# A change to a kernel

A Trainium2 kernel in Tile for eight cores. Each change is traced through the code before it is run; then its result is given, and at the end why.

## The inputs

From the reference program:

~~~python
kernel_name = 'mk_seq_postln_d1_jaxref_r4_035990'
~~~

The reference program's inputs, by name, type and shape, before any split over the cores:

~~~text
L0_attn_x: bfloat16 [16, 512, 256]
L0_attn_Wr: bfloat16 [256, 256]
L0_attn_Wk: bfloat16 [256, 256]
L0_attn_Wv: bfloat16 [256, 256]
L0_attn_Wo: bfloat16 [256, 256]
L0_attn_W1: bfloat16 [1024, 256]
L0_attn_b1: bfloat16 [1024]
L0_attn_W2: bfloat16 [256, 1024]
L0_attn_b2: bfloat16 [256]
L0_attn_ln1_g: bfloat16 [256]
L0_attn_ln1_b: bfloat16 [256]
L0_attn_ln2_g: bfloat16 [256]
L0_attn_ln2_b: bfloat16 [256]
L0_ffn_We: bfloat16 [8, 256, 256]
L0_ffn_be: bfloat16 [8, 256]
L0_ffn_Wg: bfloat16 [256, 8]
L0_ffn_bg: bfloat16 [8]
~~~

## The kernel

This version passes the check below.

~~~python
from concourse import bass, mybir
from concourse.masks import make_identity
F32 = mybir.dt.float32
BF16 = mybir.dt.bfloat16
F16 = mybir.dt.float16
U32 = mybir.dt.uint32
I32 = mybir.dt.int32
ALU = mybir.AluOpType
ACTF = mybir.ActivationFunctionType
PSUM = bass.MemoryType.PSUM
T = 512
D = 256
F = 1024
E = 8
RW = 26
HW = 34
OW = 24
SYNC = 1e-4
XS = 1.0 / 64
PAD = 64
EPS = 1e-5
DECAY = 0.9
def input_shard_spec():
    return {"L0_attn_x": (("core_a", "core_b", "hbm"), None, None)}
def kernel(tc, ins, outs):
    nc = tc.nc
    out = outs[0]
    x = ins["L0_attn_x"]
    def g(n):
        return ins["L0_attn_" + n]
    from contextlib import ExitStack
    with ExitStack() as es:
        cp = es.enter_context(tc.tile_pool(name="const", bufs=1))
        st = [es.enter_context(tc.tile_pool(name=f"s{s}", bufs=1)) for s in range(2)]
        pp = [es.enter_context(tc.tile_pool(name=f"ps{s}", bufs=4, space=PSUM)) for s in range(2)]
        def ps(s, shape=(128, 512), dt=F32):
            return pp[s].tile(list(shape), dt, tag="ps", name="ps")
        xtok = [st[s].tile([128, 4, D], BF16, name="xtok") for s in range(2)]
        nat = {n: cp.tile([128, 2, D], BF16, name="n" + n) for n in ("Wr", "Wk", "Wv", "Wo")}
        def ld_x(eng, s):
            eng.dma_start(out=xtok[s][:], in_=x[s].rearrange("(b p) d -> p b d", p=128))
        def ld_w(eng, n):
            eng.dma_start(out=nat[n][:], in_=g(n)[:, :].rearrange("(m p) d -> p m d", p=128))
        ld_x(nc.sync, 0)
        ld_w(nc.scalar, "Wr")
        ld_w(nc.gpsimd, "Wk")
        ld_w(nc.sync, "Wv")
        ld_x(nc.scalar, 1)
        ld_w(nc.sync, "Wo")
        nW1 = cp.tile([128, 8, D], BF16, name="nW1")
        nc.sync.dma_start(out=nW1[:], in_=g("W1")[:, :].rearrange("(m p) d -> p m d", p=128))
        nW2 = cp.tile([128, 2, F], BF16, name="nW2")
        nc.sync.dma_start(out=nW2[:], in_=g("W2")[:, :].rearrange("(m p) f -> p m f", p=128))
        We = cp.tile([128, 2, E, D], BF16, name="We")
        for k in range(2):
            nc.sync.dma_start(out=We[:, k], in_=ins["L0_ffn_We"][:, k * 128 : (k + 1) * 128, :].rearrange("e p o -> p e o"))
        Wg = cp.tile([128, 2, E], BF16, name="Wg")
        nc.sync.dma_start(out=Wg[:], in_=ins["L0_ffn_Wg"][:, :].rearrange("(k p) e -> p k e", p=128))
        be = cp.tile([8, D], BF16, name="be")
        nc.sync.dma_start(out=be[:], in_=ins["L0_ffn_be"][:, :])
        bg = cp.tile([1, E], BF16, name="bg")
        nc.sync.dma_start(out=bg[:], in_=ins["L0_ffn_bg"][:].unsqueeze(0))
        def colvec(src, n, name, scale=1.0):
            b = cp.tile([128, n], BF16, name=name + "b")
            nc.sync.dma_start(out=b[:], in_=src[:].rearrange("(k p) -> p k", p=128))
            f = cp.tile([128, n], F32, name=name)
            nc.gpsimd.tensor_scalar(out=f[:], in0=b[:], scalar1=scale, scalar2=0.0, op0=ALU.mult, op1=ALU.add)
            return f
        g1c = colvec(g("ln1_g"), 2, "g1c", XS)
        b1c = colvec(g("ln1_b"), 2, "b1c", XS)
        fb1 = colvec(g("b1"), 8, "fb1")
        fb2 = colvec(g("b2"), 2, "fb2")
        g2r = cp.tile([128, D], BF16, name="g2r")
        nc.sync.dma_start(out=g2r[:], in_=g("ln2_g")[:].partition_broadcast(128))
        b2r = cp.tile([128, D], BF16, name="b2r")
        nc.sync.dma_start(out=b2r[:], in_=g("ln2_b")[:].partition_broadcast(128))
        idb = cp.tile([128, 128], BF16, name="idb")
        make_identity(nc, idb[:])
        idf = cp.tile([128, 128], F32, name="idf")
        nc.gpsimd.tensor_copy(out=idf[:], in_=idb[:])
        ones1 = cp.tile([1, 128], BF16, name="ones1")
        nc.gpsimd.memset(ones1[:], 1.0)
        decay = cp.tile([128, T], F32, name="decay")
        nc.gpsimd.memset(decay[:], DECAY)
        EX = cp.tile([128, 128], BF16, name="EX")
        nc.gpsimd.tensor_scalar(out=EX[:], in0=idb[:], scalar1=1.0 / XS, scalar2=0.0, op0=ALU.mult, op1=ALU.add)
        epsc = cp.tile([128, 1], F32, name="epsc")
        nc.gpsimd.memset(epsc[:], EPS)
        onec = cp.tile([128, 1], F32, name="onec")
        nc.gpsimd.memset(onec[:], 1.0)
        iota = cp.tile([128, E], F32, name="iota")
        for e in range(E):
            nc.gpsimd.memset(iota[:, e : e + 1], float(e))
        sel = cp.tile([8, E, 128], BF16, name="sel")
        nc.gpsimd.tensor_copy(out=sel[:], in_=idb[0:8, 0:8].unsqueeze(2).to_broadcast([8, 8, 128]))
        xT = []
        WT = {}
        def evac(i, out, in_):
            if i % 2 == 0:
                nc.vector.tensor_copy(out=out, in_=in_)
            else:
                nc.scalar.copy(out=out, in_=in_)
        def tr_x(s):
            t = st[s].tile([128, 2, T], BF16, tag="xT", name="xT")
            p = ps(s, (128, 2, T), BF16)
            for k in range(2):
                for b in range(4):
                    nc.tensor.transpose(p[:, k, b * 128 : (b + 1) * 128], xtok[s][:, b, k * 128 : (k + 1) * 128], idb[:])
            for k in range(2):
                evac(k, t[:, k], p[:, k])
            xT.append(t)
        def tr_w(n, s, dt=BF16):
            t = cp.tile([128, 2, D], dt, name="T" + n)
            p = ps(s, (128, 2, D), BF16)
            for k in range(2):
                for m in range(2):
                    nc.tensor.transpose(p[:, k, m * 128 : (m + 1) * 128], nat[n][:, m, k * 128 : (k + 1) * 128], idb[:])
            evac(s, t[:], p[:])
            WT[n] = t
        def drive_tile(s, m, L, tag):
            X = st[s].tile([128, m, (T + PAD) // L, L], F32, tag=tag, name="X")
            nc.gpsimd.memset(X[:, :, 0 : PAD // L, :], 0.0)
            return X
        def drive1(s):
            X = drive_tile(s, 6, 32, "bigA")
            for i, n in enumerate(("Wr", "Wk", "Wv")):
                for m in range(2):
                    p = ps(s)
                    for k in range(2):
                        nc.tensor.matmul(p[:], lhsT=WT[n][:, k, m * 128 : (m + 1) * 128], rhs=xT[s][:, k, :], start=(k == 0), stop=(k == 1))
                    evac(m, X[:, i * 2 + m, 2:, :], p[:].rearrange("p (c l) -> p c l", l=32))
            return X
        class Lif:
            def __init__(self, s, X, m, L, W, wtag, ph):
                self.s, self.X, self.m, self.L, self.W, self.C = s, X, m, L, W, T // L
                C_ = self.C
                self.Wt = st[s].tile([128, m, C_, L], F32, tag=wtag, name="W" + ph)
                self.v = st[s].tile([128, m, C_], F32, name="v" + ph)
                self.wt = st[s].tile([128, m, C_], F32, name="wt" + ph)
                self.v0 = st[s].tile([128, m, C_], F32, name="v0" + ph)
                self.ve = st[s].tile([128, m, C_ + 1], F32, name="ve" + ph)
                self.dm = st[s].tile([128, 1], F32, name="dm" + ph)
                nc.gpsimd.memset(self.ve[:, :, 0:1], 0.0)
            def drive(self, q):
                return self.X[:, :, q // self.L : q // self.L + self.C, q % self.L]
            def reset(self, out, w):
                nc.vector.scalar_tensor_tensor(out=out, in0=w, scalar=2.0, in1=w, op0=ALU.is_lt, op1=ALU.mult)
            def charge(self, out, v, x):
                nc.vector.scalar_tensor_tensor(out=out, in0=v, scalar=0.5, in1=x, op0=ALU.mult, op1=ALU.add)
            def run(self, j):
                W = self.W
                if j == 0:
                    return
                wp = self.drive(PAD - W) if j == 1 else (self.wt[:] if j <= W else self.Wt[:, :, :, j - 1 - W])
                v = self.v0 if j == W else self.v
                self.reset(v[:], wp)
                self.charge(self.wt[:] if j < W else self.Wt[:, :, :, j - W], v[:], self.drive(PAD - W + j))
            def border(self):
                self.reset(self.ve[:, :, 1:], self.Wt[:, :, :, self.L - 1])
            def check(self):
                self.border()
                nc.vector.tensor_tensor(out=self.v[:], in0=self.v0[:], in1=self.ve[:, :, 0 : self.C], op=ALU.subtract)
                nc.vector.tensor_reduce(out=self.dm[:], in_=self.v[:], op=ALU.max, axis=mybir.AxisListType.XY, apply_absolute_value=True)
            def repair(self):
                nc.vector.tensor_copy(out=self.v0[:], in_=self.ve[:, :, 0 : self.C])
                for j in range(self.L):
                    v = self.v0 if j == 0 else self.v
                    if j:
                        self.reset(v[:], self.Wt[:, :, :, j - 1])
                    self.charge(self.Wt[:, :, :, j], v[:], self.drive(PAD + j))
            def serial(self):
                L = self.L
                v = self.v[:, :, 0]
                for t in range(T):
                    w = self.Wt[:, :, t // L, t % L]
                    xt = self.X[:, :, (PAD + t) // L, t % L]
                    if t == 0:
                        nc.vector.tensor_copy(out=w, in_=xt)
                    else:
                        self.reset(v, self.Wt[:, :, (t - 1) // L, (t - 1) % L])
                        self.charge(w, v, xt)
        def bad(lifs, name):
            p = ps(0, (1, 2))
            for i, l in enumerate(lifs):
                nc.tensor.matmul(p[0:1, 0:1], lhsT=l.dm[:], rhs=onec[:], start=(i == 0), stop=(i == 1))
            f = cp.tile([1, 1], I32, name=name)
            nc.vector.tensor_scalar(out=f[:], in0=p[0:1, 0:1], scalar1=SYNC, scalar2=None, op0=ALU.is_gt)
            return nc.vector.value_load(f[0:1, 0:1])
        def still_bad(lifs, name):
            sq = cp.tile([128, 32], F32, tag="sq", name="sq")
            tr = cp.tile([128, 32], F32, tag="sqt", name="sqt")
            mf = cp.tile([128, 1], F32, tag="mf", name="mf")
            f = cp.tile([128, 1], I32, tag="fi", name=name)
            nc.vector.memset(sq[:], 0.0)
            nc.vector.tensor_tensor(out=sq[:, 0:1], in0=lifs[0].dm[:], in1=lifs[1].dm[:], op=ALU.max)
            nc.vector.transpose(out=tr[:], in_=sq[:])
            nc.vector.tensor_reduce(out=mf[:], in_=tr[:], op=ALU.max, axis=mybir.AxisListType.X)
            nc.vector.tensor_scalar(out=f[:], in0=mf[:], scalar1=SYNC, scalar2=None, op0=ALU.is_gt)
            v = [nc.vector.value_load(f[q * 32 : q * 32 + 1, 0:1]) for q in range(4)]
            return v[0] + v[1] + v[2] + v[3]
        def lif_phase(lifs, post, ph):
            for j in range(lifs[0].W + lifs[0].L):
                for l in lifs:
                    l.run(j)
            for l in lifs:
                l.check()
            flag = bad(lifs, "f" + ph)
            for l in lifs:
                post(l)
            with tc.If(flag != 0):
                for l in lifs:
                    l.repair()
                for l in lifs:
                    l.check()
                again = still_bad(lifs, "a" + ph)
                with tc.If(again != 0):
                    for l in lifs:
                        l.serial()
                for l in lifs:
                    post(l)
        def rstd_of(s, mv, tag, want_nm=True):
            n = mv.shape[1]
            sd = st[s].tile([128, n], F32, name="sd" + tag)
            nc.scalar.activation(out=sd[:], in_=mv[:, :, 1], func=ACTF.Sqrt, bias=epsc[:], scale=1.0)
            r = st[s].tile([128, n], F32, name="r" + tag)
            nc.vector.reciprocal(out=r[:], in_=sd[:])
            if not want_nm:
                return r, None
            nm = st[s].tile([128, n], F32, name="nm" + tag)
            nc.vector.scalar_tensor_tensor(out=nm[:], in0=mv[:, :, 0], scalar=-1.0, in1=r[:], op0=ALU.mult, op1=ALU.mult)
            return r, nm
        def stats(s, zs, tag):
            bs = st[s].tile([128, 4, 6], F32, name="bs" + tag)
            mv = st[s].tile([128, 4, 2], F32, name="mv" + tag)
            for b in range(4):
                nc.vector.bn_stats(out=bs[:, b], in_=zs[b])
                nc.vector.bn_aggr(out=mv[:, b], in_=bs[:, b])
            return mv
        def normalize(b, out, z, mv, r, nm):
            if b % 2:
                nc.scalar.activation(out=out, in_=z, func=ACTF.Identity, scale=r[:, b : b + 1], bias=nm[:, b : b + 1])
            else:
                nc.vector.tensor_scalar(out=out, in0=z, scalar1=mv[:, b, 0:1], scalar2=r[:, b : b + 1], op0=ALU.subtract, op1=ALU.mult)
        def zbanks(s):
            banks = [ps(s), ps(s)]
            return banks, [banks[b // 2][:, (b % 2) * D : (b % 2 + 1) * D] for b in range(4)]
        def add_T(zs, t, ident, first, last):
            for b in range(4):
                for k in range(2):
                    nc.tensor.matmul(
                        zs[b][:, k * 128 : (k + 1) * 128], lhsT=t[:, k, b * 128 : (b + 1) * 128], rhs=ident[:],
                        start=(first and b % 2 == 0 and k == 0), stop=(last and b % 2 == 1 and k == 1), skip_group_check=True,
                    )
        tr_x(0)
        tr_w("Wr", 0)
        tr_w("Wk", 1)
        tr_w("Wv", 0)
        X1 = [drive1(0)]
        tr_x(1)
        X1.append(drive1(1))
        tr_w("Wo", 0)
        W1T = cp.tile([128, 2, F], BF16, name="W1T")
        for k in range(2):
            p = ps(1, (128, F), BF16)
            for m in range(8):
                nc.tensor.transpose(p[:, m * 128 : (m + 1) * 128], nW1[:, m, k * 128 : (k + 1) * 128], idb[:])
            nc.scalar.copy(out=W1T[:, k, :], in_=p[:])
        W2T = cp.tile([128, 8, D], BF16, name="W2T")
        for h in range(2):
            p = ps(1, (128, 4, D), BF16)
            for f in range(4):
                for m in range(2):
                    ff = h * 4 + f
                    nc.tensor.transpose(p[:, f, m * 128 : (m + 1) * 128], nW2[:, m, ff * 128 : (ff + 1) * 128], idb[:])
            nc.scalar.copy(out=W2T[:, h * 4 : (h + 1) * 4, :], in_=p[:])
        xb, y = [], []
        for s in range(2):
            t = st[s].tile([128, 4, D], F32, name="xb")
            for b in range(4):
                nc.gpsimd.tensor_tensor(out=t[:, b], in0=xtok[s][:, b], in1=b2r[:], op=ALU.add)
            xb.append(t)
            y.append(st[s].tile([128, 2, T], F16, tag="y", name="y"))
        hk = [st[s].tile([128, 2, T], F32, tag="c8", name="hk") for s in range(2)]
        sk = [st[s].tile([128, T], BF16, name="sk") for s in range(2)]
        def post1(l):
            s = l.s
            fl = lambda m: l.Wt[:, m].rearrange("p c l -> p (c l)")
            kv, h = hk[s][:, 0], hk[s][:, 1]
            for k in range(2):
                nc.vector.tensor_scalar(out=sk[s][:], in0=fl(2 + k), scalar1=2.0, scalar2=None, op0=ALU.is_ge)
                nc.vector.scalar_tensor_tensor(out=kv, in0=fl(4 + k), scalar=2.0, in1=sk[s][:], op0=ALU.is_ge, op1=ALU.mult)
                nc.vector.tensor_tensor_scan(out=h, data0=decay[:], data1=kv, initial=0.0, op0=ALU.mult, op1=ALU.add)
                nc.vector.scalar_tensor_tensor(out=y[s][:, k], in0=fl(k), scalar=2.0, in1=h, op0=ALU.is_ge, op1=ALU.mult)
        lif_phase([Lif(s, X1[s], 6, 32, RW, "bigB", "1") for s in range(2)], post1, "1")
        x1h, X2 = [], []
        for s in range(2):
            banks, zs = zbanks(s)
            add_T(zs, xT[s], idb, True, False)
            for b in range(4):
                for k in range(2):
                    nc.tensor.matmul(zs[b], lhsT=y[s][:, k, b * 128 : (b + 1) * 128], rhs=WT["Wo"][:, k, :], start=False, stop=(k == 1 and b % 2 == 1), skip_group_check=True)
            mv = stats(s, zs, "1")
            r, nm = rstd_of(s, mv, "1")
            x1n = st[s].tile([128, 4, D], F32, tag="tokA", name="x1n")
            for b in range(4):
                normalize(b, x1n[:, b], zs[b], mv, r, nm)
            t = st[s].tile([128, 2, T], F16, name="x1h")
            for k in range(2):
                p = ps(s)
                for b in range(4):
                    nc.tensor.transpose(p[:, b * 128 : (b + 1) * 128], x1n[:, b, k * 128 : (k + 1) * 128], idf[:])
                if k:
                    nc.scalar.activation(out=t[:, k], in_=p[:], func=ACTF.Identity, scale=g1c[:, k : k + 1], bias=b1c[:, k : k + 1])
                else:
                    nc.vector.tensor_scalar(out=t[:, k], in0=p[:], scalar1=g1c[:, k : k + 1], scalar2=b1c[:, k : k + 1], op0=ALU.mult, op1=ALU.add)
            x1h.append(t)
        def drive_evac(i, X, f, L, p, scale, bias):
            o = X[:, f, PAD // L :, :]
            pi = p[:].rearrange("p (c l) -> p c l", l=L)
            if i % 2:
                nc.scalar.activation(out=o, in_=pi, func=ACTF.Identity, bias=bias, scale=scale)
            else:
                nc.vector.tensor_scalar(out=o, in0=pi, scalar1=scale, scalar2=bias, op0=ALU.mult, op1=ALU.add)
        for s in range(2):
            X = drive_tile(s, 8, 32, "bigA")
            for f in range(8):
                p = ps(s)
                for k in range(2):
                    nc.tensor.matmul(p[:], lhsT=W1T[:, k, f * 128 : (f + 1) * 128], rhs=x1h[s][:, k, :], start=(k == 0), stop=(k == 1))
                drive_evac(f, X, f, 32, p, 1.0 / XS, fb1[:, f : f + 1])
            X2.append(X)
        s1 = [st[s].tile([128, 8, T], BF16, tag="c8", name="s1") for s in range(2)]
        def post2(l):
            for f in range(8):
                nc.vector.tensor_scalar(out=s1[l.s][:, f], in0=l.Wt[:, f].rearrange("p c l -> p (c l)"), scalar1=2.0, scalar2=None, op0=ALU.is_ge)
        lif_phase([Lif(s, X2[s], 8, 32, HW, "bigB", "2") for s in range(2)], post2, "2")
        X3 = []
        for s in range(2):
            X = drive_tile(s, 2, 16, "X3")
            for m in range(2):
                p = ps(s)
                for f in range(8):
                    nc.tensor.matmul(p[:], lhsT=W2T[:, f, m * 128 : (m + 1) * 128], rhs=s1[s][:, f, :], start=(f == 0), stop=(f == 7))
                drive_evac(m, X, m, 16, p, 1.0, fb2[:, m : m + 1])
            X3.append(X)
        s2 = [st[s].tile([128, 2, T], BF16, name="s2") for s in range(2)]
        def post3(l):
            for m in range(2):
                nc.vector.tensor_scalar(out=s2[l.s][:, m], in0=l.Wt[:, m].rearrange("p c l -> p (c l)"), scalar1=2.0, scalar2=None, op0=ALU.is_ge)
        lif_phase([Lif(s, X3[s], 2, 16, OW, "w3", "3") for s in range(2)], post3, "3")
        def tail(s):
            banks, zs = zbanks(s)
            add_T(zs, x1h[s], EX, True, False)
            add_T(zs, s2[s], idb, False, True)
            mv = stats(s, zs, "2")
            r, nm = rstd_of(s, mv, "2", False)
            t3 = st[s].tile([128, 4, D], F32, tag="tokA", name="t3")
            for b in range(4):
                nc.vector.scalar_tensor_tensor(out=t3[:, b], in0=zs[b], scalar=mv[:, b, 0:1], in1=g2r[:], op0=ALU.subtract, op1=ALU.mult)
            for b in range(4):
                nc.vector.scalar_tensor_tensor(out=t3[:, b], in0=t3[:, b], scalar=r[:, b : b + 1], in1=xb[s][:, b], op0=ALU.mult, op1=ALU.add)
            mv = stats(s, [t3[:, b] for b in range(4)], "3")
            r, nm = rstd_of(s, mv, "3")
            x3 = st[s].tile([128, 4, D], F32, tag="X3", name="x3")
            for b in range(4):
                normalize(b, x3[:, b], t3[:, b], mv, r, nm)
            xh = st[s].tile([128, 2, T], BF16, tag="xT", name="x3h")
            xl = st[s].tile([128, 2, T], BF16, tag="x3l", name="x3l")
            for k in range(2):
                p = ps(s)
                for b in range(4):
                    nc.tensor.transpose(p[:, b * 128 : (b + 1) * 128], x3[:, b, k * 128 : (k + 1) * 128], idf[:])
                nc.scalar.copy(out=xh[:, k], in_=p[:])
                nc.vector.tensor_tensor(out=xl[:, k], in0=p[:], in1=xh[:, k], op=ALU.subtract)
            lp = ps(s, (128, 4, E))
            for b in range(4):
                tok = slice(b * 128, (b + 1) * 128)
                for i, xx in enumerate((xh, xl)):
                    for k in range(2):
                        nc.tensor.matmul(lp[:, b], lhsT=xx[:, k, tok], rhs=Wg[:, k, :], start=(i == 0 and k == 0), stop=False)
                nc.tensor.matmul(lp[:, b], lhsT=ones1[:], rhs=bg[:], start=False, stop=True)
            lg = st[s].tile([128, 4, E], F32, name="lg")
            nc.vector.tensor_copy(out=lg[:], in_=lp[:])
            mx = st[s].tile([128, 4, 8], F32, name="mx")
            ix = st[s].tile([128, 4, 8], U32, name="ix")
            for b in range(4):
                nc.vector.max(out=mx[:, b], in_=lg[:, b])
            dd = st[s].tile([128, 4], F32, name="dd")
            nc.vector.tensor_tensor(out=dd[:], in0=mx[:, :, 1], in1=mx[:, :, 0], op=ALU.subtract)
            ee = st[s].tile([128, 4], F32, name="ee")
            nc.scalar.activation(out=ee[:], in_=dd[:], func=ACTF.Exp)
            for b in range(4):
                nc.vector.max_index(out=ix[:, b], in_max=mx[:, b], in_values=lg[:, b])
            ixf = st[s].tile([128, 4, 2], F32, name="ixf")
            nc.vector.tensor_copy(out=ixf[:], in_=ix[:, :, 0:2])
            G = st[s].tile([128, 2, 4, E], F32, name="G")
            for i in range(2):
                nc.vector.tensor_tensor(out=G[:, i], in0=iota[:].unsqueeze(1).to_broadcast([128, 4, E]), in1=ixf[:, :, i : i + 1].to_broadcast([128, 4, E]), op=ALU.is_equal)
            gt = st[s].tile([128, 4, 2], F32, name="gt")
            den = st[s].tile([128, 4], F32, name="den")
            nc.vector.tensor_scalar(out=den[:], in0=ee[:], scalar1=1.0, scalar2=None, op0=ALU.add)
            nc.vector.reciprocal(out=gt[:, :, 0], in_=den[:])
            nc.vector.tensor_tensor(out=gt[:, :, 1], in0=gt[:, :, 0], in1=ee[:], op=ALU.mult)
            for i in range(2):
                nc.vector.tensor_tensor(out=G[:, i], in0=G[:, i], in1=gt[:, :, i : i + 1].to_broadcast([128, 4, E]), op=ALU.mult)
            nc.vector.tensor_tensor(out=G[:, 0], in0=G[:, 0], in1=G[:, 1], op=ALU.add)
            p = ps(s, (8, 512))
            for b in range(4):
                nc.tensor.transpose(p[:, b * 128 : (b + 1) * 128], G[:, 0, b, :], idf[:])
            GT = st[s].tile([8, T], BF16, name="GT")
            nc.scalar.copy(out=GT[:], in_=p[:])
            Gb = st[s].tile([128, E, T], BF16, tag="bigB", name="Gb")
            xs = st[s].tile([128, 2, E, T], BF16, tag="bigA", name="xs")
            for e in range(E):
                p = ps(s)
                nc.tensor.matmul(p[:], lhsT=sel[:, e, :], rhs=GT[:], start=True, stop=True)
                nc.scalar.copy(out=Gb[:, e, :], in_=p[:])
                for k in range(2):
                    eng = nc.gpsimd if (k == 1 and e % 3 == 2) else nc.vector
                    eng.tensor_tensor(out=xs[:, k, e, :], in0=xh[:, k, :], in1=Gb[:, e, :], op=ALU.mult)
            banks, zs = zbanks(s)
            add_T(zs, xh, idb, True, False)
            add_T(zs, xl, idb, False, False)
            for b in range(4):
                tok = slice(b * 128, (b + 1) * 128)
                nc.tensor.matmul(zs[b], lhsT=GT[:, tok], rhs=be[:], start=False, stop=False, skip_group_check=True)
                for e in range(E):
                    for k in range(2):
                        nc.tensor.matmul(zs[b], lhsT=xs[:, k, e, tok], rhs=We[:, k, e, :], start=False, stop=(e == 7 and k == 1 and b % 2 == 1), skip_group_check=True)
            mv = stats(s, zs, "4")
            r, nm = rstd_of(s, mv, "4")
            mine = st[s].tile([128, 4, D], BF16, tag="x3l", name="mine")
            for b in range(4):
                normalize(b, mine[:, b], zs[b], mv, r, nm)
            evt = st[s].tile([128, 8, 4 * D], BF16, tag="bigB", name="every")
            ev = evt[:]
            with tc.collective(replica_groups=[list(range(8))], shared_outs=[ev], sems=1) as cc:
                (recv,) = cc.sems
                cc.remote_dma_broadcast_einops(ev, mine[:].rearrange("p b d -> p (b d)"), remote_sem=recv, repeat="R p f -> S p R f")
                cc.wait_inc(recv, 16, acquire=[ev])
            o = out[:, :, :].rearrange("(r s) (b p) d -> s p r b d", s=2, p=128)
            for b in range(4):
                nc.sync.dma_start(out=o[s][:, :, b, :], in_=ev[:, :, b * D : (b + 1) * D])
        for s in range(2):
            tail(s)
~~~

## The check

Each version is built for the chip and then run in the instruction-level simulator with its race detector on. The run must end, and the outputs must be finite and agree with the reference within bounds. A version can fail by a data race, a semaphore race, a deadlock, NaN or inf, wrong values, a read of memory that it has not written, or a refusal by the build. The simulator fills memory that was never written with NaN and refuses most reads of bytes that still belong to an earlier tile. Tile gives a tile its slot at its first write; tiles of one tag take their slots in the order in which the code first writes them, while other ready work may be reordered; a deadlock over slots is found when the kernel is built. The race detector takes semaphore waits and drains, with what follows from them, as order. Queue order serves between TensorE's matmuls and transposes, except in the row-tile case below; on another engine it does not order a compute instruction's write after an earlier compute instruction's read, whatever the distance. It also counts as data races, when nothing orders them, two engines on one PSUM bank and 32-partition quadrant, reads included; two matmuls from different row tiles of one tiling mode into one bank and quadrant; and two Pool instructions in which different Q7 cores both read or both write the same 16 partitions, the cores being counted from each operand's start partition. A wait on an engine's compute instruction covers its earlier compute instructions. Most reads of SBUF or PSUM bytes last written under another tensor's name are refused, padding included.

## Change 1, to the kernel above

~~~diff
--- before.py
+++ after.py
@@ -12,10 +12,10 @@
 D = 256
 F = 1024
 E = 8
-RW = 26
-HW = 34
-OW = 24
-SYNC = 1e-4
+RW = 23
+HW = 31
+OW = 21
+SYNC = 2.0**-10
 XS = 1.0 / 64
 PAD = 64
 EPS = 1e-5
@@ -207,23 +207,26 @@
             flag = bad(lifs, "f" + ph)
             for l in lifs:
                 post(l)
-            with tc.If(flag != 0):
+            with tc.If(flag != 0, preferred_fallthrough_block=False):
                 for l in lifs:
                     l.repair()
                 for l in lifs:
                     l.check()
                 again = still_bad(lifs, "a" + ph)
-                with tc.If(again != 0):
+                with tc.If(again != 0, preferred_fallthrough_block=False):
                     for l in lifs:
                         l.serial()
                 for l in lifs:
                     post(l)
         def rstd_of(s, mv, tag, want_nm=True):
             n = mv.shape[1]
-            sd = st[s].tile([128, n], F32, name="sd" + tag)
-            nc.scalar.activation(out=sd[:], in_=mv[:, :, 1], func=ACTF.Sqrt, bias=epsc[:], scale=1.0)
             r = st[s].tile([128, n], F32, name="r" + tag)
-            nc.vector.reciprocal(out=r[:], in_=sd[:])
+            if tag == "4":
+                nc.gpsimd.tensor_scalar(out=r[:], in0=mv[:, :, 1], scalar1=EPS, scalar2=-0.5, op0=ALU.add, op1=ALU.pow)
+            else:
+                sd = st[s].tile([128, n], F32, name="sd" + tag)
+                nc.scalar.activation(out=sd[:], in_=mv[:, :, 1], func=ACTF.Sqrt, bias=epsc[:], scale=1.0)
+                nc.vector.reciprocal(out=r[:], in_=sd[:])
             if not want_nm:
                 return r, None
             nm = st[s].tile([128, n], F32, name="nm" + tag)
@@ -354,16 +357,21 @@
             add_T(zs, s2[s], idb, False, True)
             mv = stats(s, zs, "2")
             r, nm = rstd_of(s, mv, "2", False)
+            yield
             t3 = st[s].tile([128, 4, D], F32, tag="tokA", name="t3")
             for b in range(4):
                 nc.vector.scalar_tensor_tensor(out=t3[:, b], in0=zs[b], scalar=mv[:, b, 0:1], in1=g2r[:], op0=ALU.subtract, op1=ALU.mult)
             for b in range(4):
                 nc.vector.scalar_tensor_tensor(out=t3[:, b], in0=t3[:, b], scalar=r[:, b : b + 1], in1=xb[s][:, b], op0=ALU.mult, op1=ALU.add)
             mv = stats(s, [t3[:, b] for b in range(4)], "3")
+            yield
             r, nm = rstd_of(s, mv, "3")
             x3 = st[s].tile([128, 4, D], F32, tag="X3", name="x3")
             for b in range(4):
                 normalize(b, x3[:, b], t3[:, b], mv, r, nm)
+            if s == 1:
+                nc.scalar.preload_act_table(ACTF.Exp)
+            yield
             xh = st[s].tile([128, 2, T], BF16, tag="xT", name="x3h")
             xl = st[s].tile([128, 2, T], BF16, tag="x3l", name="x3l")
             for k in range(2):
@@ -372,6 +380,7 @@
                     nc.tensor.transpose(p[:, b * 128 : (b + 1) * 128], x3[:, b, k * 128 : (k + 1) * 128], idf[:])
                 nc.scalar.copy(out=xh[:, k], in_=p[:])
                 nc.vector.tensor_tensor(out=xl[:, k], in0=p[:], in1=xh[:, k], op=ALU.subtract)
+            yield
             lp = ps(s, (128, 4, E))
             for b in range(4):
                 tok = slice(b * 128, (b + 1) * 128)
@@ -387,6 +396,7 @@
                 nc.vector.max(out=mx[:, b], in_=lg[:, b])
             dd = st[s].tile([128, 4], F32, name="dd")
             nc.vector.tensor_tensor(out=dd[:], in0=mx[:, :, 1], in1=mx[:, :, 0], op=ALU.subtract)
+            yield
             ee = st[s].tile([128, 4], F32, name="ee")
             nc.scalar.activation(out=ee[:], in_=dd[:], func=ACTF.Exp)
             for b in range(4):
@@ -404,6 +414,7 @@
             for i in range(2):
                 nc.vector.tensor_tensor(out=G[:, i], in0=G[:, i], in1=gt[:, :, i : i + 1].to_broadcast([128, 4, E]), op=ALU.mult)
             nc.vector.tensor_tensor(out=G[:, 0], in0=G[:, 0], in1=G[:, 1], op=ALU.add)
+            yield
             p = ps(s, (8, 512))
             for b in range(4):
                 nc.tensor.transpose(p[:, b * 128 : (b + 1) * 128], G[:, 0, b, :], idf[:])
@@ -427,6 +438,7 @@
                 for e in range(E):
                     for k in range(2):
                         nc.tensor.matmul(zs[b], lhsT=xs[:, k, e, tok], rhs=We[:, k, e, :], start=False, stop=(e == 7 and k == 1 and b % 2 == 1), skip_group_check=True)
+            yield
             mv = stats(s, zs, "4")
             r, nm = rstd_of(s, mv, "4")
             mine = st[s].tile([128, 4, D], BF16, tag="x3l", name="mine")
@@ -441,5 +453,6 @@
             o = out[:, :, :].rearrange("(r s) (b p) d -> s p r b d", s=2, p=128)
             for b in range(4):
                 nc.sync.dma_start(out=o[s][:, :, b, :], in_=ev[:, :, b * D : (b + 1) * D])
-        for s in range(2):
-            tail(s)
+        run = [tail(s) for s in range(2)]
+        while run:
+            run = [t for t in run if next(t, "end") != "end"]
~~~

### Trace

1. The hunks in order.
- Constants: `RW` 26→23, `HW` 34→31, `OW` 24→21, `SYNC` 1e-4→2^-10. These touch `drive` indices, the trip count of `run`, and the flag thresholds.
- Both `tc.If` calls gain `preferred_fallthrough_block=False`.
- `rstd_of`: tile `r` is requested before `sd`. For tag "4", `r` comes from one Pool instruction, add then `pow`, and no `sd4` exists.
- `tail` becomes a generator with seven `yield`s, touching pools `s0`/`s1`, `ps0`/`ps1` and the two collectives.
- `nc.scalar.preload_act_table(ACTF.Exp)` is issued when `s == 1`.
- The driver replaces `tail(0); tail(1)` by a round-robin.

2. Do the shorter warm-ups still index inside `X`? `drive(q)` is `self.X[:, :, q // self.L : q // self.L + self.C, q % self.L]`.
- Phase 1: L=32, C=16, chunk dimension 576/32=18. Trip j=0 returns. At j=1, `drive(41)` takes chunks 1..16, column 9, and the charge takes `drive(42)`. At j=23, `drive(64)` takes chunks 2..17. The last j is 54: `drive(95)`, chunks 2..17, column 31.
- Phase 2: the first q is 33, chunks 1..16; the last is 95.
- Phase 3: L=16, C=32, dimension 36. The first q is 43, chunks 2..33; the last is 64-21+36=79, chunks 4..35.
Chunks 0..1 (0..3 in phase 3) are zeroed by `drive_tile`; the rest are written by `evac` or `drive_evac`. All reads are covered.

3. Is every state tile written before it is read? For RW=23, j=1 reads `X` and writes `v` and `wt`. A middle trip j=12 reads `wt` and writes `v`, `wt`. At j=23 the condition `j <= W` reads `wt`, `v` is `v0`, and the charge writes `Wt[..., 0]`. At j=24 it reads `Wt[..., 0]`. At j=54 it writes index 31 and `border` reads `self.L - 1`=31. `v0` has its writer before `check`, and `ve[:, :, 0:1]` has the memset.

4. Can fewer warm-up steps give wrong spikes? Without a spike mismatch the starting error halves each step: below 2 after 21 steps is about 2^-20, well below 2^-10. A recent mismatch leaves a larger difference, which `bad` sees, and `repair`, a second `check`, and `serial` follow. The wider threshold admits single differences between 1e-4 and 9.8e-4, which come from a mismatch roughly 11 to 14 steps before the border. Such a chunk changes a spike only if some `w` then lies within that halving distance of 2.0. Few chunks should meet both conditions, and one spike changes a small part of the output. The printed lines cannot exclude it; it remains a slight risk under F.

5. Does the If argument alter data flow? The bodies and their predicates are the same. The name suggests which block is placed as the fall-through. How the builder treats it is not shown, so nothing is decided against it here.

6. Is the Pool instruction legal? `in0=mv[:, :, 1]` is SBUF fp32 [128,4] with an 8-byte step, and `out=r[:]` is SBUF [128,4]. Neither is PSUM, which GpSimd may not touch as the Trainium skill's PSUM page states. `mv` is `mv4`, written by `bn_aggr` on Vector, and Tile draws the cross-engine dependency. Both operands start at partition 0, so each Q7 core stays on its own 16 partitions. `nm` on Vector and `normalize` on both engines read `r` afterwards, as tracked tile reads. The value is (var+1e-5)^-0.5, with var ≥ 0 up to rounding: finite, and the same quantity as 1/sqrt(var+eps). That Pool takes `pow` is not stated by the Trainium skill.

7. Does the skipped `sd4` leave a reader? Only the `else` branch reads `sd`. In that branch `sd` is written by the activation before `reciprocal`. Requesting `r` earlier claims nothing, since a slot is taken at the first write.

8. Does the generator execute every segment once? Each trip calls `next(t, "end")` for tail 0, then tail 1. A `yield` gives None, which stays in the list. After seven trips both are alive; the eighth runs `mv = stats(s, zs, "4")` through the stores and returns "end" for both. `run` becomes empty and the loop stops. Locals such as `zs`, `mv`, `xh` belong to each generator, and `s` is its argument. No yield lies inside `with tc.collective`.

9. Could interleaving deadlock on slots? All tail tiles come from `st[s]` or `pp[s]`, so a tail's order within its tags stays as in the earlier code. In `ps0`, the four slots serve `zs` (2), two transposes, `lp`, the gate transpose, eight `p` for e=0..7, then `zs` (2). At most two banks stay open across a yield; the readers of the first pair are the stats and the `t3` instructions of the next segment, which need no new bank. Tail 1 uses `ps1`. Four plus four banks fill the eight, and no bank is shared between tails, so the new overlap adds no bank conflict between them.

10. SBUF tags across yields: `tokA` goes x1n→t3, whose readers are finished earlier in program order. `X3` goes from the phase 3 drive to `x3`, after the conditional block. `xT` goes to `x3h` after `add_T(zs, xT[s], ...)`. `bigB` goes `Wt`→`Gb`→`evt`; the last `Gb` readers are the `xs` products. `x3l` goes `xl`→`mine`, and `xl` is last read by `add_T(zs, xl, ...)` in the preceding segment. Each chain is within one `s`, and Tile's releases order the reuse.

11. Do the adjacent collectives mix? Tail 0 opens its own context with `sems=1`, broadcasts, waits 16, and issues its stores before tail 1 opens the next. `ev` differs by pool, and `shared_outs=[ev]` declares the destination on both. All eight cores build the same order: collective 0, then 1, as formerly. Peers writing early into a `bigB` slot is what the shared-output declaration is there to hold back; its internals are not printed.

12. Table preload: both tails' `rstd_of(..., "3")` Sqrt calls precede it in code order, because tail 0's third segment is issued before tail 1's. Later Scalar work is copies, Exp and Identity. The Trainium skill's ScalarE page says cheap functions sit in every set and that a load is put before an activation that needs one, so reordering a Sqrt past the preload would cost time, not values. The instruction names no tile.

13. Weighing: indices, first writes, slots and collective order close. The remaining risks are a builder refusal of `pow` on Pool or of the preload call, and a rare spike flip under the looser `SYNC`. The riskiest new access is Pool reading `mv[:, :, 1]` and writing `r`; it closes through `nc.vector.bn_aggr(out=mv[:, b], in_=bs[:, b])` as tracked SBUF producer, with `r` read only after. The forecast is that it passes.

Verdict before the run: it passes the check (chance of passing: 84 in 100).

### Result

The version was refused by the build.

~~~text
AssertionError: tensor_scalar on nc.gpsimd: op0=add and op1=pow must each be one of bypass, add, subtract, mult, max, min, is_equal, is_gt, is_ge, is_le, is_lt, the Pool engine's TENSOR_SCALAR op set (neuron-cc: NCC_IXCG966 "Instruction engine check failed (Pool)"; a bit-vector op pair is a Vector-engine-only form there, NCC_IBIR766). not_equal and the bit-vector ops run on nc.vector.tensor_scalar; divide, pow, mod and abs_max on neither engine's tensor_scalar
~~~

## Trying a fix

Step 13 held a refusal of `pow` on Pool only as a remaining risk; the build confirms it. The message quotes op0=add and op1=pow, and both must be in Pool's TENSOR_SCALAR set. `add` is listed and `pow` is not. The added line `nc.gpsimd.tensor_scalar(out=r[:], in0=mv[:, :, 1], scalar1=EPS, scalar2=-0.5, op0=ALU.add, op1=ALU.pow)` brings it about, reached from `rstd_of(s, mv, "4")`. Moving it to `nc.vector` would not help, because the message excludes `pow` on either engine's tensor_scalar. No other printed line uses `pow`. A repair has to supply (var+EPS)^-0.5 for tag "4" by accepted instructions. The `else` branch does so with `Sqrt` and `nc.vector.reciprocal` for tags "1" to "3", so only the `if` branch goes.

~~~diff
--- before.py
+++ after.py
@@ -222,10 +222,7 @@
             n = mv.shape[1]
             r = st[s].tile([128, n], F32, name="r" + tag)
-            if tag == "4":
-                nc.gpsimd.tensor_scalar(out=r[:], in0=mv[:, :, 1], scalar1=EPS, scalar2=-0.5, op0=ALU.add, op1=ALU.pow)
-            else:
-                sd = st[s].tile([128, n], F32, name="sd" + tag)
-                nc.scalar.activation(out=sd[:], in_=mv[:, :, 1], func=ACTF.Sqrt, bias=epsc[:], scale=1.0)
-                nc.vector.reciprocal(out=r[:], in_=sd[:])
+            sd = st[s].tile([128, n], F32, name="sd" + tag)
+            nc.scalar.activation(out=sd[:], in_=mv[:, :, 1], func=ACTF.Sqrt, bias=epsc[:], scale=1.0)
+            nc.vector.reciprocal(out=r[:], in_=sd[:])
             if not want_nm:
                 return r, None
~~~

Tag "4" again uses the instructions that passed before the change, and `sd4` adds only 16 bytes of data per partition in each pool, as in the original kernel. Both `tc.If` calls and the Exp preload are traced before the refused line, so the builder already accepted those calls. What may still be hidden is a fault in scheduling the interleaved tails or a spike flip under the looser `SYNC`. Slots and banks close in the trace, so a pass is likely. Chance of passing: 86 in 100.

The patched version passed the check.

The pass confirms that the `pow` instruction was the fault and that the interleaved tails, shorter warm-ups and wider `SYNC` get through the check together; none was tested alone, and the patched version was not run on a chip. The patch cures the fault. It gives up the change's Pool path for tag "4": a `Sqrt` activation now follows the Exp preload. No other place needs mending.

## Why change 1 failed

The deciding rule is that `op0` and `op1` of a `tensor_scalar` must each be an operation the issuing engine takes; it comes from the build's assertion. Before the change, the kernel's Pool `tensor_scalar` calls, in `colvec` and for `EX`, used only `mult` and `add`, and the rstd was a `Sqrt` activation followed by Vector's `reciprocal`. The change gives Pool `op1=ALU.pow`, which is not in its op set.

On a chip. The build refuses this version, so no program exists and nothing reaches a chip.

On a chip. The build refuses this version, so no program exists and nothing reaches a chip.

The trace in hindsight. Step 6 stopped short of the deciding question. It headed itself "Is the Pool instruction legal?", checked memory, partitions and the value, and left the operator open. What it did check holds. Step 13 went wrong: it kept the operator as a mere remaining risk, named the dependency on `bn_aggr` as what closes the access, and forecast a pass. A correct producer says nothing about whether the engine has the operation.

The printed code offered a warning: no `pow` appeared anywhere in the passing kernel. That is a hint and not proof; the exact op list appears only in the message.

Step 12's remark that later Scalar work is copies, Exp and Identity no longer holds in the patched version, where a `Sqrt` for tag "4" comes after the preload; by that step's own reasoning this does not touch values.

To carry over. When a change moves arithmetic to a Pool `tensor_scalar`, check each of `op0` and `op1` against that engine's op set as well as checking memory and partitions; `pow` is refused there, and by the message on Vector's `tensor_scalar` too.
